# A change to a kernel

A Trainium2 kernel in raw Bass. Each change is traced through the code before it is run; then its result is given, and at the end why.

## The inputs

From the reference program:

~~~python
kernel_name = 'mk_gnn_resnorm_d1_gnn_r8_9aa351'
~~~

The reference program's inputs, by name, type and shape:

~~~text
x: float32 [4096, 512]
src: int32 [131072]
dst: int32 [131072]
edge_attr_8: float32 [131072, 8]
L0_gnn_Wq: float32 [512, 512]
L0_gnn_bq: float32 [512]
L0_gnn_Wk: float32 [512, 512]
L0_gnn_bk: float32 [512]
L0_gnn_Wv: float32 [512, 512]
L0_gnn_bv: float32 [512]
L0_gnn_Wo: float32 [512, 512]
L0_gnn_bo: float32 [512]
L0_gnn_ln1_g: float32 [512]
L0_gnn_ln1_b: float32 [512]
L0_gnn_ln2_g: float32 [512]
L0_gnn_ln2_b: float32 [512]
L0_gnn_W1: float32 [512, 1024]
L0_gnn_b1: float32 [1024]
L0_gnn_W2: float32 [1024, 512]
L0_gnn_b2: float32 [512]
~~~

## The kernel

This version passes the check below. Parts that the changes do not touch are left out, as marked.

~~~python
from contextlib import ExitStack
import concourse.bass as bass
from concourse import mybir
F32 = mybir.dt.float32
BF16 = mybir.dt.bfloat16
I32 = mybir.dt.int32
ALU = mybir.AluOpType
ACT = mybir.ActivationFunctionType
AX = mybir.AxisListType
P = 128
HEADS = 8
GROUP = 8
SUB = GROUP // 2
STREAMS = 8
REC = 12
LO = 64
# ... lines 17 to 19 left out
TINY = 1.0e-30
RESET_AT = 400
NO_COL = 1 << 20
def layer_kernel(nc, x, src, dst, edge_bias, Wq, bq, Wk, bk, Wv, bv, Wo, bo, ln1_g, ln1_b,
                 ln2_g, ln2_b, W1, b1, W2, b2, out):
    L, C = x.shape
    E = src.shape[0]
    HID = W1.shape[1]
    D = C // HEADS
    NT = L // P
    KT = C // P
    HT = HID // P
    HI = L // LO
    COLS = E // P
    STEPS = COLS // STREAMS
    SPI = STEPS // NT
# ... lines 36 to 43 stand in the diff
    records = nc.dram_tensor("records", [NBLK * GROUP, REC], F32, kind="Internal").ap()
    row_info = nc.dram_tensor("row_info", [L, 4], F32, kind="Internal").ap()
    row_key = nc.dram_tensor("row_key", [L], F32, kind="Internal").ap()
    rows_ranked = nc.dram_tensor("rows_ranked", [L, 4], F32, kind="Internal").ap()
    n_groups = nc.dram_tensor("n_groups", [1, NT], I32, kind="Internal").ap()
    qx = nc.dram_tensor("qx", [L, 2 * C], F32, kind="Internal").ap()
    kv = nc.dram_tensor("kv", [L, 2 * C], F32, kind="Internal").ap()
    blocks = records.rearrange("(n g) r -> n (g r)", g=GROUP)
    with ExitStack() as ctx:
        def sb(name, shape, dt=F32):
            return ctx.enter_context(nc.sbuf_tensor(name, shape, dt))
        def sem(name):
            return ctx.enter_context(nc.semaphore(name))
        region_a = sb("region_a", [P, 2 * GROUP * 2 * C])
        KV = [region_a[:, h * GROUP * 2 * C:(h + 1) * GROUP * 2 * C].rearrange("p (s c) -> p s c", s=GROUP)
              for h in range(2)]
        edge_sb = region_a[:, 0:COLS * HEADS]
        at = COLS * HEADS
        src_f, hi_f, lo_f = (region_a[:, at + i * COLS:at + (i + 1) * COLS] for i in range(3))
        int_a, int_b, dst_i = (region_a[:, at + i * COLS:at + (i + 1) * COLS].bitcast(I32) for i in range(3, 6))
        x_in = region_a[:, COLS * (HEADS + 6):COLS * (HEADS + 6) + C]
        region_b = sb("region_b", [P, KT * C + KT * HID + HT * C])
        Wqkv = region_b[:, 0:3 * KT * C].rearrange("p (w k n) -> p w k n", w=3, k=KT)
        keys_all = region_b[:, 3 * KT * C:3 * KT * C + L]
# ... lines 68 to 74 stand in the diff
            pos_c[0] += words
            return v
        srcb = [part(STREAMS * P) for _ in range(2)]
        hib = [part(STREAMS * P)[0:HI, :] for _ in range(2)]
        hitT = [part(STREAMS * P)[0:HI, :] for _ in range(2)]
        sel = part(STREAMS * LO)
        eq = part(STREAMS * P // 2).bitcast(BF16)
        table_sb = part(STREAMS * LO)[0:HI, :]
        qx_row, kv_row = part(2 * C), part(2 * C)
        z1, zT1 = part(C), part(C)
        greater = part(L // 2).bitcast(BF16)
        used_sort = pos_c[0]
        pos_c[0] = 0
        q_w, x_w, stage = part(C), part(C), part(2 * C)
        acc, att, attT = part(C), part(C), part(C)
# ... lines 90 to 96 stand in the diff
        lo_oh = [sb(f"lo_oh{i}", [P, STREAMS, LO], BF16) for i in range(2)]
        rank_w = sb("rank_w", [P, STREAMS])
        base_w = sb("base_w", [P, STREAMS])
        pos_i = [sb(f"pos_i{i}", [P, STREAMS], I32) for i in range(2)]
        iota_i = sb("iota_i", [P, P], I32)
        iota_f = sb("iota_f", [P, P])
        part_i = sb("part_i", [P, 1], I32)
        part_f = sb("part_f", [P, 1])
# ... lines 105 to 110 stand in the diff
        hist = sb("hist", [HI, STREAMS, LO])
        start_tab = sb("start_tab", [HI, STREAMS, LO])
        deg = sb("deg", [HI, LO])
        deg_i = sb("deg_i", [HI, LO], I32)
        nb_i = sb("nb_i", [HI, LO], I32)
# ... lines 116 to 119 left out
        rid_i = sb("rid_i", [HI, LO], I32)
# ... lines 121 to 126 left out
        rank_i = sb("rank_i", [P, RPP], I32)
# ... lines 128 to 130 left out
        ng_i = sb("ng_i", [NT, 1], I32)
        bias3 = sb("bias3", [1, 3 * C])
        bias2 = sb("bias2", [1, 2 * C])
        ln1_cols = sb("ln1_cols", [P, 2, KT])
        ln2_cols = sb("ln2_cols", [P, 2, KT])
# ... lines 136 to 138 left out
        mv = sb("mv", [P, 2])
        std = sb("std", [P, 1])
        rstd = sb("rstd", [P, 1])
        perm = sb("perm", [P, NT + 1])
        row_w = sb("row_w", [P, 4])
        idx = [sb(f"idx{i}", [P, 1], I32) for i in range(2)]
        out_idx = sb("out_idx", [P, 1], I32)
        rec = [sb(f"rec{i}", [P, GROUP, REC]) for i in range(2)]
        sc = [sb(f"sc{i}", [P, GROUP + 1, HEADS]) for i in range(2)]
        pr = [sb(f"pr{i}", [P, GROUP + 1, HEADS]) for i in range(2)]
        m_run = sb("m_run", [P, HEADS])
        m_new = sb("m_new", [P, HEADS])
        l_run = sb("l_run", [P, HEADS])
        l_sum = sb("l_sum", [P, HEADS])
        l_inv = sb("l_inv", [P, HEADS])
        bank = [ctx.enter_context(nc.psum_tensor(f"bank{i}", [P, 512], F32)) for i in range(8)]
        count_ps = bank[0][0:HI, :]
# ... lines 156 to 162 stand in the diff
            table_cleared keys_ready turned turned_sb turned_out onehots_free onehots_ready hist_done prefix_in
# ... lines 164 to 171 stand in the diff
        SRCB = [S["srcb0"], S["srcb1"]]
# ... lines 173 to 201 stand in the diff
            sp.dma_start(dst_i, dst.rearrange("(p c) -> p c", p=P)).then_inc(S["edges_loaded"], 16)
            sp.dma_start(edge_sb, edge_bias.rearrange("(p c) h -> p (c h)", p=P)).then_inc(S["edges_loaded"], 16)
# ... lines 204 to 209 left out
            for w, b in enumerate((bq, bk, bv)):
                sp.dma_start(bias3[:, w * C:(w + 1) * C], b.rearrange("(a n) -> a n", a=1)).then_inc(S["weights_loaded"], 16)
            for w, b in enumerate((bo, b2)):
                sp.dma_start(bias2[:, w * C:(w + 1) * C], b.rearrange("(a n) -> a n", a=1)).then_inc(S["weights_loaded"], 16)
# ... lines 214 to 229 left out
            sp.dma_start(keys_all, row_key.rearrange("(a n) -> a n", a=1).broadcast_to([P, L])).then_inc(S["keys_loaded"], 16)
# ... lines 231 to 233 left out
            def load_chunks(st, b):
                sp.wait_ge(S["srcb_used"], st + 1)
                sp.dma_start(srcb[b], chunk[bass.ds(st, 1), :].broadcast_to([P, STREAMS * P])).then_inc(SRCB[b], 16)
                sp.dma_start(hib[b], chunk_hi[bass.ds(st, 1), :].broadcast_to([HI, STREAMS * P])).then_inc(SRCB[b], 16)
# ... lines 238 to 240 left out
            with sp.Fori(0, NT) as it:
                sp.wait_ge(S["x_loaded"], it * 16 + 16)
                sp.dma_start(qx[bass.ts(it, P), C:2 * C], x_in).then_inc(S["x_out"], 16)
# ... lines 244 to 254 left out
                sp.sem_inc(S["sp_held"], 1)
                sp.dma_start(qx[bass.ts(it, P), 0:C], qx_row[:, 0:C]).then_inc(S["qkv_out"], 16)
                sp.dma_start(kv[bass.ts(it, P), :], kv_row).then_inc(S["qkv_out"], 16)
            sp.wait_ge(S["x_out"], 16 * NT)
            sp.wait_ge(S["phase1_pe"], 1)
            sp.wait_ge(S["phase1_dve"], 1)
            sp.dma_start(Wo_sb, Wo.rearrange("(k p) n -> p k n", p=P)).then_inc(S["weights2"], 16)
            sp.dma_start(W1_sb, W1.rearrange("(k p) n -> p k n", p=P)).then_inc(S["weights2"], 16)
            sp.dma_start(W2_sb, W2.rearrange("(k p) n -> p k n", p=P)).then_inc(S["weights2"], 16)
# ... lines 264 to 269 left out
            with sp.Fori(0, NT) as t:
                sp.wait_ge(S["row_used"], t)
                sp.dma_start(row_w[:, :], rows_ranked[bass.ts(t, P), :]).then_inc(S["row_loaded"], 16)
        @block.gpsimd
        def _(pool):
            def hold(semaphore, value):
                pool.wait_ge(semaphore, value)
                pool.sem_inc(S["pool_held"], 1)
            pool.iota(iota_i[:, :], pattern=[[1, P]], base=0, channel_multiplier=0).then_inc(S["consts_a"], 1)
            pool.iota(part_i[:, :], pattern=[[0, 1]], base=0, channel_multiplier=1).then_inc(S["consts_a"], 1)
            pool.iota(rid_i[:, :], pattern=[[1, LO]], base=0, channel_multiplier=LO).then_inc(S["consts_a"], 1)
            pool.memset(pad_rec[:, :, 0:HEADS], PAD_BIAS).then_inc(S["pad_ready"], 1)
            pool.memset(pad_rec[:, :, HEADS:HEADS + 1].bitcast(I32), NO_COL).then_inc(S["pad_ready"], 1)
            pool.memset(pad_rec[:, :, HEADS + 1:REC], 0.0).then_inc(S["pad_ready"], 1)
            pool.memset(rec_w[0][:, :, HEADS + 1:REC], 0.0).then_inc(S["consts_c"], 1)
            pool.memset(rec_w[1][:, :, HEADS + 1:REC], 0.0).then_inc(S["consts_c"], 1)
            pool.memset(region_a[:, COLS * (HEADS + 6) + C:], 0.0).then_inc(S["consts_c"], 1)
            pool.wait_ge(S["consts_c"], 3)
            pool.wait_ge(S["table_cleared"], 16 * (NBLK * GROUP // (P * PADN)))
            with pool.Fori(0, NT) as it:
                for j in range(SPI):
                    hold(S["pos_ready"], it * SPI + j + 1)
                    hold(S["rec_ready"], it * SPI + j + 1)
# ... lines 293 to 301 left out
            pool.wait_ge(S["qkv_out"], 32 * NT)
            pool.wait_ge(S["x_out"], 16 * NT)
# ... lines 304 to 342 stand in the diff
                    pool.sem_clear(range(DMA_COUNTS[0].num, DMA_COUNTS[-1].num + 1))
                    pool.reg_mov(n_rec, 0)
                    pool.reg_mov(since, 0)
                    pool.drain().then_inc(S["restarted"], 1)
            with pool.Fori(0, NT) as t:
                n = load_count(pool, t)
                hold(S["row_loaded"], t * 16 + 16)
# ... lines 350 to 369 stand in the diff
            for i in range(max(NT - 2, 0), NT):
                pool.wait_ge(S["out_ready"], i + 1)
                pool.indirect_dma_start(out, bass.IndirectOffsetOnAxis(ap=out_idx[:, 0:1], axis=0),
                                        out_w, None).then_inc(S["out_sent"], 16)
            hold(S["rec_loaded"], pool.snap(n_rec) * 16)
            pool.wait_ge(S["out_sent"], 16 * NT)
        @block.scalar
        def _(act):
            for i, to in enumerate((qx_row, kv_row)):
                for b0 in range(0, TB, 4):
                    w = min(4, TB - b0) * P
                    act.wait_ge(S["turned"], i * ((TB + 3) // 4) + b0 // 4 + 1)
                    last = act.copy(to[:, b0 * P:b0 * P + w], bank[2 * i + b0 // 4][:, 0:w])
                last.then_inc(S["turned_sb"], 1)
# ... lines 384 to 387 left out
            with act.Fori(0, NT) as it:
                def table(j):
# ... lines 390 to 392 left out
                    act.copy(table_sb, count_ps).then_inc(S["table_ready"], 1)
                def fill(j):
                    st = it * SPI + j
                    act.wait_ge(SCAT[j % 2], (it * (SPI // 2) + j // 2) * 16 * STREAMS)
                    act.copy(rec_w[j % 2][:, :, 0:HEADS],
                             edge_sb[:, bass.ds(st * (STREAMS * HEADS), STREAMS * HEADS)].rearrange("p (s h) -> p s h", s=STREAMS)
                             )
                    act.copy(rec_w[j % 2][:, :, HEADS:HEADS + 1].rearrange("p s o -> p (s o)").bitcast(I32),
# ... lines 401 to 404 left out
                act.activation(std[:, :], mv[:, 1:2], ACT.Sqrt, bias=eps_t[:, :]).then_inc(S["std1"], 1)
                act.wait_ge(S["z1_turned"], it + 1)
                for c in range(KT):
                    last = act.activation(zT1[:, c * P:(c + 1) * P], turn_ps[:, c * P:(c + 1) * P], ACT.Identity,
                                          bias=ln1_cols[:, 1, c:c + 1], scale=ln1_cols[:, 0, c:c + 1])
                last.then_inc(S["z1_sb"], 1)
# ... lines 411 to 414 left out
                for w, to in enumerate((qx_row[:, 0:C], kv_row[:, 0:C], kv_row[:, C:2 * C])):
                    act.wait_ge(S["qkv_done"], it * 3 + w + 1)
                    act.activation(to, qkv_ps[w][:, :], ACT.Copy, scale=SCALE if w == 0 else 1.0).then_inc(S["qkv_sb"], 1)
            act.drain()
# ... lines 419 to 432 stand in the diff
            def turn_z2(k):
                act.wait_ge(S["stats_mid"], k)
                act.activation(std[:, :], mv[:, 1:2], ACT.Sqrt, bias=eps_t[:, :]).then_inc(S["std_mid"], 1)
                act.wait_ge(S["z2_turned"], k)
                for c in range(KT):
                    last = act.activation(z2T[:, c * P:(c + 1) * P], turn_ps[:, c * P:(c + 1) * P], ACT.Identity,
                                          bias=ln2_cols[:, 1, c:c + 1], scale=ln2_cols[:, 0, c:c + 1])
                last.then_inc(S["z2_sb"], 1)
            def hidden(k):
                act.wait_ge(S["h_done"], k)
                for c in range(HT):
                    ps = h_ps[c // 4][:, (c % 4) * P:(c % 4 + 1) * P]
                    act.activation(th[:, c * P:(c + 1) * P], ps, ACT.Tanh, bias=b1_half[:, c:c + 1], scale=0.5)
                    last = act.activation(hb[:, c * P:(c + 1) * P], ps, ACT.Identity, bias=b1_half[:, c:c + 1], scale=0.5)
                last.then_inc(S["h_act"], 1)
            def final(k):
                act.wait_ge(S["stats_end"], k)
                act.activation(std[:, :], mv[:, 1:2], ACT.Sqrt, bias=eps_t[:, :]).then_inc(S["std_end"], 1)
            with act.Fori(0, NT) as t:
                n = load_count(act, t)
                act.wait_ge(S["stage_loaded"], t * 16 + 16)
# ... lines 454 to 459 stand in the diff
                        turn_z2(t)
                    act.wait_ge(S["wo_done"], t)
                    act.wait_ge(S["s_ready"], t)
                    act.copy(x_w, stage[:, C:2 * C]).then_inc(S["x_ready"], 1)
# ... lines 464 to 472 stand in the diff
            final(NT)
        @block.vector
        def _(dve):
            def hold(semaphore, value):
                dve.wait_ge(semaphore, value)
                dve.sem_inc(S["dve_held"], 1)
            dve.wait_ge(S["consts_a"], 3)
            dve.tensor_copy(iota_f[:, :], iota_i[:, :])
            dve.tensor_copy(part_f[:, :], part_i[:, :])
            dve.tensor_copy(rid_f[:, :], rid_i[:, :])
            dve.memset(zeros_bf[:, :], 0.0)
            dve.memset(ones[:, :], 1.0)
# ... lines 485 to 490 stand in the diff
            dve.wait_ge(S["src_loaded"], 16)
            dve.tensor_copy(src_f, int_a)
            dve.tensor_scalar(int_b, int_a, LO.bit_length() - 1, None, ALU.arith_shift_right)
# ... lines 494 to 501 left out
            def one_hots(b, c0):
                dve.tensor_tensor(hi_oh[b][:, :, :], hi_f[:, bass.ds(c0, STREAMS)].unsqueeze(2).broadcast_to([P, STREAMS, HI]),
                                  iota_f[:, 0:HI].unsqueeze(1).broadcast_to([P, STREAMS, HI]), ALU.is_equal)
                return dve.tensor_tensor(lo_oh[b][:, :, :], lo_f[:, bass.ds(c0, STREAMS)].unsqueeze(2).broadcast_to([P, STREAMS, LO]),
                                         iota_f[:, 0:LO].unsqueeze(1).broadcast_to([P, STREAMS, LO]), ALU.is_equal)
# ... lines 507 to 513 left out
            dve.tensor_reduce(deg[:, :], hist[:, :, :].rearrange("h s l -> h l s"), AX.X, ALU.add)
# ... lines 515 to 543 left out
            def hits(b, n):
                dve.wait_ge(SRCB[b], n * 32)
                dve.tensor_scalar(hitT[b], hib[b], part_f[0:HI, 0:1], None, ALU.is_equal).then_inc(S["hit_ready"], 1)
            hits(0, 1)
            with dve.Fori(0, NT) as it:
                def step(j):
# ... lines 550 to 559 left out
                    for s in range(STREAMS):
                        last = dve.scalar_tensor_tensor(eq[:, s * P:(s + 1) * P], srcb[b][:, s * P:(s + 1) * P],
                                                        src_f[:, bass.ds(st * STREAMS + s, 1)], tri[:, :],
                                                        ALU.is_equal, ALU.mult, accum_out=rank_w[:, s:s + 1])
                    last.then_inc(S["srcb_used"], 1)
                    dve.wait_ge(S["g_done"], st + 1)
                    dve.tensor_tensor(sel, sel_ps[b][:, :], lo_oh[b][:, :, :].rearrange("p s l -> p (s l)"), ALU.mult).then_inc(S["sel_free"], 1)
                    dve.drain()
                    dve.tensor_reduce(base_w[:, :], sel.rearrange("p (s l) -> p s l", s=STREAMS), AX.X, ALU.add)
                    dve.drain()
                    dve.wait_ge(SCAT[b], (it * (SPI // 2) + j // 2) * 16 * STREAMS)
                    dve.tensor_tensor(pos_i[b][:, :], base_w[:, :], rank_w[:, :], ALU.add).then_inc(S["pos_ready"], 1)
# ... lines 572 to 575 left out
                dve.bn_aggr(mv[:, :], stats[:, :]).then_inc(S["stats1"], 1)
                dve.tensor_scalar(greater, keys_all, key_col[:, bass.ds(it, 1)], 0.0, ALU.is_gt, ALU.add,
                                  accum_out=rank_f[:, bass.ds(it, 1)])
                dve.wait_ge(S["std1"], it + 1)
                dve.reciprocal(rstd[:, :], std[:, :])
                dve.drain()
                dve.wait_ge(S["z1_turned"], it)
                dve.tensor_scalar(z1, x_in, mv[:, 0:1], rstd[:, 0:1], ALU.subtract, ALU.mult).then_inc(S["z1_ready"], 1)
# ... lines 584 to 589 left out
            dve.tensor_reduce(ng_f[:, :], ranked_sb[:, :, 3], AX.X, ALU.max)
            dve.drain()
# ... lines 592 to 602 stand in the diff
                    dve.reg_add(n_resets, n_resets, 1)
                    dve.drain().then_inc(S["quiet"], 1)
                    hold(S["restarted"], dve.snap(n_resets))
                    for r in loads:
# ... lines 607 to 655 stand in the diff
                dve.wait_ge(std_sem, k)
                dve.reciprocal(rstd[:, :], std[:, :])
                dve.drain()
            def residual(k):
                dve.wait_ge(S["wo_done"], k)
                dve.wait_ge(S["x_ready"], k)
                dve.bn_stats(stats[:, :], wo_ps[:, :])
                norm_parts(S["stats_mid"], S["std_mid"], k)
                dve.tensor_scalar(z2, wo_ps[:, :], mv[:, 0:1], rstd[:, 0:1], ALU.subtract, ALU.mult).then_inc(S["z2_ready"], 1)
                dve.tensor_tensor(s_w, wo_ps[:, :], x_w, ALU.add).then_inc(S["s_ready"], 1)
            def silu(k):
                dve.wait_ge(S["h_act"], k)
                dve.scalar_tensor_tensor(hT, th, 1.0, hb, ALU.add, ALU.mult).then_inc(S["h_ready"], 1)
            def last_norm(k):
                dve.wait_ge(S["y_done"], k)
                dve.bn_stats(stats[:, :], y_ps[:, :])
                norm_parts(S["stats_end"], S["std_end"], k)
                dve.wait_ge(S["out_sent"], dve.snap(n_out) * 16)
                dve.reg_add(n_out, n_out, 1)
# ... lines 675 to 708 stand in the diff
        @block.tensor
        def _(pe):
            pe.wait_ge(S["keys_ready"], 1)
            for i, of in enumerate((src_f, hi_f)):
                for b in range(TB):
                    last = pe.transpose(bank[2 * i + b // 4][:, (b % 4) * P:(b % 4 + 1) * P], of[:, b * P:(b + 1) * P], ident[:, :])
                    if b % 4 == 3 or b == TB - 1:
                        last.then_inc(S["turned"], 1)
            pe.wait_ge(S["turned_sb"], 2)
            pe.matmul(count_ps, zeros_bf[:, 0:HI], zeros_bf[:, :], start=True, stop=True)
            pe.sem_inc(S["onehots_free"], 2)
            pe.sem_inc(S["srcb_used"], 2)
            def count(b):
                for s in range(STREAMS):
                    last = pe.matmul(count_ps[:, s * LO:(s + 1) * LO], hi_oh[b][:, s, :], lo_oh[b][:, s, :],
                                     start=False, stop=True, skip_group_check=True)
                return last
# ... lines 726 to 730 left out
            pe.sem_inc(S["hist_done"], 1)
# ... lines 732 to 737 left out
            pe.sem_inc(S["sel_free"], 1)
            with pe.Fori(0, NT) as it:
                def step(j):
# ... lines 741 to 745 left out
                    for s in range(STREAMS):
                        last = pe.matmul(sel_ps[b][:, s * LO:(s + 1) * LO], hitT[b][:, s * P:(s + 1) * P],
                                         table_sb[:, s * LO:(s + 1) * LO], start=True, stop=True)
                    last.then_inc(S["g_done"], 1)
                    pe.wait_ge(S["oh1_ready"], st + 1)
                    count(b).then_inc(S["counted1"], 1)
                def project(w):
                    pe.wait_ge(S["qkv_sb"], it * 3)
                    pe.matmul(qkv_ps[w][:, :], ones[:, :], bias3[:, w * C:(w + 1) * C], start=True, stop=False)
                    for c in range(KT):
                        last = pe.matmul(qkv_ps[w][:, :], zT1[:, c * P:(c + 1) * P], Wqkv[:, w, c, :],
                                         start=False, stop=c == KT - 1)
                    last.then_inc(S["qkv_done"], 1)
                step(0)
                pe.wait_ge(S["z1_ready"], it + 1)
                for c in range(KT):
                    last = pe.transpose(turn_ps[:, c * P:(c + 1) * P], z1[:, c * P:(c + 1) * P], ident[:, :])
                last.then_inc(S["z1_turned"], 1)
# ... lines 764 to 771 left out
            pe.sem_inc(S["phase1_pe"], 1)
            pe.wait_ge(S["qkv_sb"], 3 * NT)
# ... lines 774 to 794 stand in the diff
                    last = pe.transpose(turn_ps[:, c * P:(c + 1) * P], att[:, c * P:(c + 1) * P], ident[:, :])
                last.then_inc(S["att_turned"], 1)
                pe.matmul(wo_ps[:, :], ones[:, :], bias2[:, 0:C], start=True, stop=False)
                pe.wait_ge(S["x_ready"], k)
                pe.matmul(wo_ps[:, :], ident[:, :], x_w, start=False, stop=False)
                pe.wait_ge(S["att_sb"], k)
                for c in range(KT):
                    last = pe.matmul(wo_ps[:, :], attT[:, c * P:(c + 1) * P], Wo_sb[:, c, :], start=False, stop=c == KT - 1)
                last.then_inc(S["wo_done"], 1)
            def up(k):
                pe.wait_ge(S["z2_ready"], k)
                for c in range(KT):
                    last = pe.transpose(turn_ps[:, c * P:(c + 1) * P], z2[:, c * P:(c + 1) * P], ident[:, :])
                last.then_inc(S["z2_turned"], 1)
                pe.wait_ge(S["z2_sb"], k)
                for m in range(HT):
                    for c in range(KT):
                        last = pe.matmul(h_ps[m // 4][:, (m % 4) * P:(m % 4 + 1) * P], W1_sb[:, c, m * P:(m + 1) * P],
                                         z2T[:, c * P:(c + 1) * P], start=c == 0, stop=c == KT - 1)
                last.then_inc(S["h_done"], 1)
            def down(k):
                pe.matmul(y_ps[:, :], ones[:, :], bias2[:, C:2 * C], start=True, stop=False)
                pe.wait_ge(S["s_ready"], k)
                pe.matmul(y_ps[:, :], ident[:, :], s_w, start=False, stop=False)
                pe.wait_ge(S["h_ready"], k)
                for m in range(HT):
                    last = pe.matmul(y_ps[:, :], hT[:, m * P:(m + 1) * P], W2_sb[:, m, :], start=False, stop=m == HT - 1)
                last.then_inc(S["y_done"], 1)
# ... lines 823 to 828 stand in the diff
                        up(t)
# ... lines 830 to 836 stand in the diff
_INS = ["x", "src", "dst", "edge_attr_8"] + ["L0_gnn_" + n for n in (
    "Wq", "bq", "Wk", "bk", "Wv", "bv", "Wo", "bo", "ln1_g", "ln1_b", "ln2_g", "ln2_b", "W1", "b1", "W2", "b2")]
# ... lines 839 to 854 left out
~~~

## The check

Each version is built for the chip and then run in the instruction-level simulator with its race detector on. The run must end, and the outputs must be finite and agree with the reference within bounds. A version can fail by a data race, a semaphore race, a deadlock, NaN or inf, wrong values, a read of memory that it has not written, or a refusal by the build. The simulator fills memory that was never written with NaN and refuses most reads of bytes that still belong to an earlier tile.

## Change 1, to the kernel above

~~~diff
--- before.py
+++ after.py
@@ -36,8 +36,10 @@
     TB = COLS // P
     RPP = L // P
     NBLK = E // GROUP + 2 * L
+    SH = GROUP * HEADS
     PADN = 96
     SCALE = float(D) ** -0.5
+    assert 2 * SH == P
     assert SPI % 2 == 0 and SPI * NT == STEPS and (NBLK * GROUP) % (P * PADN) == 0
     srcT = nc.dram_tensor("srcT", [COLS, P], F32, kind="Internal").ap()
     hiT = nc.dram_tensor("hiT", [COLS, P], F32, kind="Internal").ap()
@@ -68,7 +70,7 @@
         Wo_sb = region_b[:, 0:KT * C].rearrange("p (k n) -> p k n", k=KT)
         W1_sb = region_b[:, KT * C:KT * C + KT * HID].rearrange("p (k n) -> p k n", k=KT)
         W2_sb = region_b[:, KT * C + KT * HID:].rearrange("p (k n) -> p k n", k=HT)
-        region_c = sb("region_c", [P, 12800])
+        region_c = sb("region_c", [P, 13440])
         pos_c = [0]
         def part(words):
             v = region_c[:, pos_c[0]:pos_c[0] + words]
@@ -90,7 +92,8 @@
         s_w, z2, z2T, out_w = part(C), part(C), part(C), part(C)
         th, hb, hT = part(HID), part(HID), part(HID)
         prods = part(GROUP * C).rearrange("p (s c) -> p s c", s=GROUP)
-        assert max(used_sort, pos_c[0]) <= 12800
+        scT_sb, vT_sb = part(P), part(C)
+        assert max(used_sort, pos_c[0]) <= 13440
         pad_rec = sb("pad_rec", [P, PADN, REC])
         rec_w = [sb(f"rec_w{i}", [P, STREAMS, REC]) for i in range(2)]
         hi_oh = [sb(f"hi_oh{i}", [P, STREAMS, HI], BF16) for i in range(2)]
@@ -105,6 +108,9 @@
         ident = sb("ident", [P, P])
         tri = sb("tri", [P, P])
         triT = sb("triT", [P, P])
+        fold = sb("fold", [P, SH])
+        part_half = sb("part_half", [P, 1])
+        half_i = sb("half_i", [P, 1], I32)
         ones = sb("ones", [1, P])
         zeros_bf = sb("zeros_bf", [P, STREAMS * LO], BF16)
         eps_t = sb("eps_t", [P, 1])
@@ -156,7 +162,8 @@
         sel_ps = [bank[1], bank[6]]
         turn_ps = bank[2]
         qkv_ps = bank[3:6]
-        pv_ps = bank[0:2]
+        scT_ps, sc_ps = bank[0][:, 0:P], bank[0][:, P:P + SH]
+        vT_ps, acc_ps = bank[1], bank[7]
         wo_ps, y_ps = bank[3], bank[4]
         h_ps = bank[5:7]
         names = """kv00 kv01 kv10 kv11 rec_loaded src_loaded edges_loaded weights_loaded consts_a pad_ready
@@ -164,8 +171,9 @@
             prefix_out info_ready info_out keys_loaded srcb0 srcb1 srcb_used hit_ready g_done sel_free oh1_ready
             counted1 table_ready pos_ready rec_ready scat0 scat1 x_loaded stats1 std1 z1_ready z1_turned z1_sb x_out
             qkv_done qkv_sb qkv_out rank_ready ranked ranked_loaded ng_ready ng_out phase1_dve phase1_act
-            phase1_pe weights2 row_loaded row_used stage_loaded q_ready x_ready idx_set bias_used0 bias_used1
-            sc0 sc1 ex0 ex1 pv00 pv01 pv10 pv11 pe00 pe01 pe10 pe11 pv_free0 pv_free1 att_ready att_turned
+            phase1_pe weights2 row_loaded row_used stage_loaded q_ready x_ready idx_set bias_used prods_ready scT_ready
+            scT_sb_ready sc_summed sc_ready p_ready v_dve v_act summed0 summed1 vT_sb_ready acc_ready acc_taken
+            att_ready att_turned
             att_sb wo_done z2_ready z2_turned z2_sb h_done h_act h_ready y_done out_ready out_sent consts_c
             q_used s_ready quiet restarted pool_held dve_held sp_held stats_end stats_mid std_end std_mid""".split()
         S = {n: sem(n) for n in names}
@@ -173,29 +181,30 @@
         SCAT = [S["scat0"], S["scat1"]]
         DMA_COUNTS = [S[n] for n in ("kv00", "kv01", "kv10", "kv11", "rec_loaded")]
         KVS = [[S["kv00"], S["kv01"]], [S["kv10"], S["kv11"]]]
-        PVS = [[S["pv00"], S["pv01"]], [S["pv10"], S["pv11"]]]
-        PES = [[S["pe00"], S["pe01"]], [S["pe10"], S["pe11"]]]
-        SC, EX = [S["sc0"], S["sc1"]], [S["ex0"], S["ex1"]]
-        BIAS_USED = [S["bias_used0"], S["bias_used1"]]
-        PV_FREE = [S["pv_free0"], S["pv_free1"]]
+        SUMMED = [S["summed0"], S["summed1"]]
         block = ctx.enter_context(nc.Block())
         def load_count(eng, t):
             return eng.value_load(n_groups[0:1, bass.ds(t, 1)], min_val=1, max_val=NBLK)
-        def tile_groups(eng, n, half, between=None, after=None, reset=None):
-            half(0, first=True)
+        def tile_groups(eng, n, f, body, between=None, after=None, reset=None):
+            body(f, first=True, more=n > 1, at_reset=False)
             if between:
                 between()
             with eng.If(n > 1):
-                half(1, first=False)
+                body(1 - f, first=False, more=n > 2, at_reset=True)
             if after:
                 after()
             with eng.If(n > 2):
                 with eng.Fori(1, (n + 1) // 2) as i:
                     if reset:
                         reset()
-                    half(0, first=False)
-                    with eng.If(i * 2 + 1 < n):
-                        half(1, first=False)
+                    body(f, first=False, more=n > i * 2 + 1, at_reset=False)
+                    with eng.If(n > i * 2 + 1):
+                        body(1 - f, first=False, more=n > i * 2 + 2, at_reset=True)
+        def by_half(eng, groups, tile):
+            with eng.If(eng.snap(groups) % 2 > 0):
+                tile(1)
+            with eng.Else():
+                tile(0)
         @block.sync
         def _(sp):
             sp.dma_start(int_a, src.rearrange("(p c) -> p c", p=P)).then_inc(S["src_loaded"], 16)
@@ -304,39 +313,41 @@
             pool.wait_ge(S["phase1_dve"], 1)
             pool.wait_ge(S["phase1_act"], 1)
             pool.wait_ge(S["ng_out"], 16)
-            used = [pool.alloc_register(f"pool_used{h}") for h in range(2)]
+            groups = pool.alloc_register("pool_groups")
             n_rec = pool.alloc_register("pool_recs")
             n_idx = pool.alloc_register("pool_idx")
             n_out = pool.alloc_register("pool_outs")
             since = pool.alloc_register("pool_since")
             n_resets = pool.alloc_register("pool_resets")
-            for r in (*used, n_rec, n_idx, n_out, since, n_resets):
+            for r in (groups, n_rec, n_idx, n_out, since, n_resets):
                 pool.reg_mov(r, 0)
             def load_records(h):
                 pool.reg_add(n_rec, n_rec, 1)
                 pool.indirect_dma_start(rec[h][:, :, :].rearrange("p s r -> p (s r)"), None, blocks,
                                         bass.IndirectOffsetOnAxis(ap=idx[h][:, 0:1], axis=0)).then_inc(S["rec_loaded"], 16)
-            def half(h, first):
-                u = pool.snap(used[h])
+            def body(h, first, more, at_reset):
+                g = pool.snap(groups)
                 k = pool.snap(n_idx)
                 hold(S["rec_loaded"], pool.snap(n_rec) * 16)
                 for a in range(2):
-                    hold(PES[h][a], u)
+                    hold(SUMMED[a], g)
                     for s in range(a * SUB, (a + 1) * SUB):
                         pool.indirect_dma_start(KV[h][:, s, :], None, kv,
                                                 bass.IndirectOffsetOnAxis(ap=rec[h][:, s, HEADS:HEADS + 1].bitcast(I32), axis=0),
                                                 bounds_check=L - 1, oob_is_err=False).then_inc(KVS[h][a], 16)
-                pool.tensor_scalar(idx[1 - h][:, :], idx[h][:, :], 1.0, row_w[:, 2:3], ALU.add, ALU.min).then_inc(S["idx_set"], 1)
-                pool.reg_add(n_idx, n_idx, 1)
-                pool.reg_add(used[h], used[h], 1)
+                pool.reg_add(groups, groups, 1)
                 if h == 0:
                     pool.reg_add(since, since, 1)
-                hold(S["idx_set"], k + 1)
-                hold(BIAS_USED[1 - h], pool.snap(used[1 - h]))
-                load_records(1 - h)
+                with pool.If(more):
+                    pool.tensor_scalar(idx[1 - h][:, :], idx[h][:, :], 1.0, row_w[:, 2:3], ALU.add, ALU.min).then_inc(S["idx_set"], 1)
+                    pool.reg_add(n_idx, n_idx, 1)
+                    hold(S["idx_set"], k + 1)
+                    hold(S["bias_used"], g + 1)
+                    load_records(1 - h)
             def reset():
                 with pool.If(pool.snap(since) > RESET_AT):
                     pool.reg_add(n_resets, n_resets, 1)
+                    hold(S["rec_loaded"], pool.snap(n_rec) * 16)
                     hold(S["quiet"], pool.snap(n_resets))
                     pool.drain()
                     pool.dma_reset(range(DMA_COUNTS[0].num, DMA_COUNTS[-1].num + 1))
@@ -350,20 +361,23 @@
                 hold(S["x_ready"], t)
                 pool.indirect_dma_start(stage, None, qx,
                                         bass.IndirectOffsetOnAxis(ap=row_w[:, 0:1].bitcast(I32), axis=0)).then_inc(S["stage_loaded"], 16)
-                hold(S["rec_loaded"], pool.snap(n_rec) * 16)
-                k = pool.snap(n_idx)
-                pool.tensor_copy(idx[0][:, :], row_w[:, 1:2].bitcast(I32)).then_inc(S["idx_set"], 1)
-                pool.reg_add(n_idx, n_idx, 1)
-                hold(S["idx_set"], k + 1)
-                hold(BIAS_USED[0], pool.snap(used[0]))
-                load_records(0)
+                def first_records(f):
+                    k = pool.snap(n_idx)
+                    pool.tensor_copy(idx[f][:, :], row_w[:, 1:2].bitcast(I32)).then_inc(S["idx_set"], 1)
+                    pool.reg_add(n_idx, n_idx, 1)
+                    hold(S["idx_set"], k + 1)
+                    hold(S["bias_used"], pool.snap(groups))
+                    load_records(f)
                 def send():
                     with pool.If(t > 1):
                         hold(S["out_ready"], pool.snap(n_out) + 1)
                         pool.reg_add(n_out, n_out, 1)
                         pool.indirect_dma_start(out, bass.IndirectOffsetOnAxis(ap=out_idx[:, 0:1], axis=0),
                                                 out_w, None).then_inc(S["out_sent"], 16)
-                tile_groups(pool, n, half, between=send, reset=reset)
+                def tile(f):
+                    first_records(f)
+                    tile_groups(pool, n, f, body, between=send, reset=reset)
+                by_half(pool, groups, tile)
                 hold(S["stage_loaded"], t * 16 + 16)
                 hold(S["idx_set"], pool.snap(n_idx))
                 pool.engine_nop().then_inc(S["row_used"], 1)
@@ -419,14 +433,38 @@
             act.mul(b1_half[:, :], b1_col[:, :], 0.5).then_inc(S["phase1_act"], 1)
             act.drain()
             act.wait_ge(S["ng_out"], 16)
-            used = [act.alloc_register(f"act_used{h}") for h in range(2)]
-            for r in used:
+            groups = act.alloc_register("act_groups")
+            n_scT = act.alloc_register("act_scT")
+            n_vT = act.alloc_register("act_vT")
+            for r in (groups, n_scT, n_vT):
                 act.reg_mov(r, 0)
-            def half(h, first):
-                u = act.snap(used[h])
-                act.wait_ge(SC[h], u + 1)
-                act.activation(pr[h][:, :, :], sc[h][:, :, :], ACT.Exp).then_inc(EX[h], 1)
-                act.reg_add(used[h], used[h], 1)
+            def take_scT():
+                n = act.snap(n_scT)
+                act.wait_ge(S["scT_ready"], n + 1)
+                act.copy(scT_sb, scT_ps).then_inc(S["scT_sb_ready"], 1)
+                act.reg_add(n_scT, n_scT, 1)
+            def take_vT():
+                n = act.snap(n_vT)
+                act.wait_ge(SUMMED[1], n + 2)
+                act.wait_ge(S["acc_ready"], n)
+                act.copy(vT_sb, vT_ps[:, :]).then_inc(S["vT_sb_ready"], 1)
+                act.reg_add(n_vT, n_vT, 1)
+            def body(h, first, more, at_reset):
+                g = act.snap(groups)
+                if not first:
+                    take_vT()
+                act.wait_ge(S["sc_ready"], g + 1)
+                act.activation(pr[h][:, :, :], sc[h][:, :, :], ACT.Exp).then_inc(S["p_ready"], 1)
+                act.drain()
+                for s in range(SUB, GROUP):
+                    for hd in range(HEADS):
+                        v = KV[h][:, s, C + hd * D:C + (hd + 1) * D]
+                        last = act.activation(v, v, ACT.Copy, scale=pr[h][:, s, hd:hd + 1])
+                    if s == SUB:
+                        with act.If(more):
+                            take_scT()
+                last.then_inc(S["v_act"], 1)
+                act.reg_add(groups, groups, 1)
             def turn_att(k):
                 act.wait_ge(S["att_turned"], k)
                 act.copy(attT, turn_ps[:, :]).then_inc(S["att_sb"], 1)
@@ -454,6 +492,9 @@
                 act.wait_ge(S["q_used"], t)
                 act.copy(q_w, stage[:, 0:C]).then_inc(S["q_ready"], 1)
                 with act.If(t > 0):
+                    take_vT()
+                take_scT()
+                with act.If(t > 0):
                     turn_att(t)
                 def between():
                     with act.If(t > 0):
@@ -464,9 +505,10 @@
                 def after():
                     with act.If(t > 0):
                         hidden(t)
-                tile_groups(act, n, half, between, after)
+                by_half(act, groups, lambda f: tile_groups(act, n, f, body, between, after))
                 with act.If(t > 0):
                     final(t)
+            take_vT()
             turn_att(NT)
             turn_z2(NT)
             hidden(NT)
@@ -485,6 +527,11 @@
             dve.memset(ones_lo[:, :], 1.0)
             dve.memset(eps_t[:, :], EPS)
             dve.drain()
+            dve.tensor_scalar(half_i[:, :], part_i[:, :], 1, None, ALU.arith_shift_right)
+            dve.drain()
+            dve.tensor_copy(part_half[:, :], half_i[:, :])
+            dve.drain()
+            dve.tensor_scalar(fold[:, :], iota_f[:, 0:SH], part_half[:, 0:1], None, ALU.is_equal)
             dve.tensor_scalar(ident[:, :], iota_f[:, :], part_f[:, 0:1], None, ALU.is_equal)
             dve.tensor_scalar(tri[:, :], iota_f[:, :], part_f[:, 0:1], None, ALU.is_lt)
             dve.tensor_scalar(triT[:, :], iota_f[:, :], part_f[:, 0:1], None, ALU.is_gt)
@@ -592,11 +639,13 @@
             dve.tensor_scalar(ng_i[:, :], ng_f[:, :], 1.0, None, ALU.max).then_inc(S["ng_ready"], 1)
             dve.wait_ge(S["ng_out"], 16)
             dve.wait_ge(S["qkv_out"], 32 * NT)
-            used = [dve.alloc_register(f"dve_used{h}") for h in range(2)]
+            groups = dve.alloc_register("dve_groups")
+            n_prods = dve.alloc_register("dve_prods")
+            n_acc = dve.alloc_register("dve_acc")
             loads = [dve.alloc_register(f"dve_loads{h}") for h in range(2)]
             n_out = dve.alloc_register("dve_outs")
             n_resets = dve.alloc_register("dve_resets")
-            for r in (*used, *loads, n_out, n_resets):
+            for r in (groups, n_prods, n_acc, *loads, n_out, n_resets):
                 dve.reg_mov(r, 0)
             def reset():
                 with dve.If(dve.snap(loads[0]) > RESET_AT):
@@ -607,49 +656,54 @@
                         dve.reg_mov(r, 0)
             def heads(ap):
                 return ap.rearrange("p (h d) -> p h d", h=HEADS)
-            def rescale(h, u):
-                dve.tensor_tensor(heads(acc), heads(acc), pr[h][:, GROUP, :].unsqueeze(2).broadcast_to([P, HEADS, D]), ALU.mult)
+            def products(h):
+                n = dve.snap(n_prods)
+                loaded = dve.snap(loads[h]) * (16 * SUB) + 16 * SUB
+                dve.wait_ge(S["scT_ready"], n)
                 for a in range(2):
-                    hold(PES[h][a], u)
-                dve.drain()
-                dve.tensor_tensor(acc, acc, pv_ps[h][:, :], ALU.add).then_inc(PV_FREE[h], 1)
-                dve.drain()
-            def half(h, first):
-                u = dve.snap(used[h])
-                loaded = dve.snap(loads[h]) * (16 * SUB) + 16 * SUB
+                    dve.wait_ge(KVS[h][a], loaded)
+                    last = dve.tensor_tensor(prods[:, a * SUB:(a + 1) * SUB, :], KV[h][:, a * SUB:(a + 1) * SUB, 0:C],
+                                             q_w.unsqueeze(1).broadcast_to([P, SUB, C]), ALU.mult)
+                last.then_inc(S["prods_ready"], 1)
+                dve.reg_add(n_prods, n_prods, 1)
+                dve.reg_add(loads[h], loads[h], 1)
+            def add_sum():
+                n = dve.snap(n_acc)
+                dve.wait_ge(S["acc_ready"], n + 1)
+                dve.tensor_tensor(acc, acc, acc_ps[:, :], ALU.add).then_inc(S["acc_taken"], 1)
+                dve.reg_add(n_acc, n_acc, 1)
+            def body(h, first, more, at_reset):
+                g = dve.snap(groups)
+                with dve.If(more):
+                    if at_reset:
+                        reset()
+                    products(1 - h)
                 s_all = sc[h][:, 0:GROUP, :]
-                for a in range(2):
-                    part_kv = KV[h][:, a * SUB:(a + 1) * SUB, 0:C]
-                    prod = prods[:, a * SUB:(a + 1) * SUB, :]
-                    dve.wait_ge(KVS[h][a], loaded)
-                    dve.tensor_tensor(prod, part_kv, q_w.unsqueeze(1).broadcast_to([P, SUB, C]), ALU.mult)
-                    dve.drain()
-                    dve.tensor_reduce(sc[h][:, a * SUB:(a + 1) * SUB, :], prod.rearrange("p s (h d) -> p s h d", h=HEADS), AX.X, ALU.add)
-                dve.drain()
-                dve.tensor_tensor(s_all, s_all, rec[h][:, :, 0:HEADS], ALU.add).then_inc(BIAS_USED[h], 1)
+                dve.wait_ge(S["sc_summed"], g + 1)
+                dve.tensor_tensor(s_all, sc_ps.rearrange("p (s h) -> p s h", s=GROUP), rec[h][:, :, 0:HEADS], ALU.add).then_inc(S["bias_used"], 1)
                 dve.drain()
                 dve.tensor_reduce(m_new[:, :], s_all.rearrange("p s h -> p h s"), AX.X, ALU.max)
                 dve.drain()
                 dve.tensor_tensor(m_new[:, :], m_new[:, :], m_run[:, :], ALU.max)
                 dve.drain()
                 dve.tensor_tensor(s_all, s_all, m_new[:, :].unsqueeze(1).broadcast_to([P, GROUP, HEADS]), ALU.subtract)
-                dve.tensor_tensor(sc[h][:, GROUP, :], m_run[:, :], m_new[:, :], ALU.subtract).then_inc(SC[h], 1)
+                dve.tensor_tensor(sc[h][:, GROUP, :], m_run[:, :], m_new[:, :], ALU.subtract).then_inc(S["sc_ready"], 1)
                 dve.drain()
                 dve.tensor_copy(m_run[:, :], m_new[:, :])
                 if not first:
-                    rescale(1 - h, dve.snap(used[1 - h]))
-                dve.wait_ge(EX[h], u + 1)
-                for a in range(2):
-                    part_kv = KV[h][:, a * SUB:(a + 1) * SUB, C:2 * C].rearrange("p s (h d) -> p s h d", h=HEADS)
-                    dve.tensor_tensor(part_kv, part_kv,
-                                      pr[h][:, a * SUB:(a + 1) * SUB, :].unsqueeze(3).broadcast_to([P, SUB, HEADS, D]),
-                                      ALU.mult).then_inc(PVS[h][a], 1)
+                    add_sum()
+                dve.wait_ge(S["p_ready"], g + 1)
+                part_kv = KV[h][:, 0:SUB, C:2 * C].rearrange("p s (h d) -> p s h d", h=HEADS)
+                dve.tensor_tensor(part_kv, part_kv,
+                                  pr[h][:, 0:SUB, :].unsqueeze(3).broadcast_to([P, SUB, HEADS, D]),
+                                  ALU.mult).then_inc(S["v_dve"], 1)
                 dve.tensor_reduce(l_sum[:, :], pr[h][:, 0:GROUP, :].rearrange("p s h -> p h s"), AX.X, ALU.add)
                 dve.tensor_tensor(l_run[:, :], l_run[:, :], pr[h][:, GROUP, :], ALU.mult)
                 dve.drain()
                 dve.tensor_tensor(l_run[:, :], l_run[:, :], l_sum[:, :], ALU.add)
-                dve.reg_add(used[h], used[h], 1)
-                dve.reg_add(loads[h], loads[h], 1)
+                dve.tensor_tensor(heads(acc), heads(acc), pr[h][:, GROUP, :].unsqueeze(2).broadcast_to([P, HEADS, D]), ALU.mult)
+                dve.drain()
+                dve.reg_add(groups, groups, 1)
             def norm_parts(stats_sem, std_sem, k):
                 dve.drain()
                 dve.bn_aggr(mv[:, :], stats[:, :]).then_inc(stats_sem, 1)
@@ -675,34 +729,35 @@
                 dve.tensor_copy(out_idx[:, :], perm[:, bass.ds(k, 1)].bitcast(I32))
                 dve.tensor_scalar(out_w, y_ps[:, :], mv[:, 0:1], rstd[:, 0:1], ALU.subtract, ALU.mult)
                 dve.drain().then_inc(S["out_ready"], 1)
+            def finish():
+                add_sum()
+                dve.tensor_scalar(l_inv[:, :], l_run[:, :], TINY, None, ALU.max)
+                dve.drain()
+                dve.reciprocal(l_inv[:, :], l_inv[:, :])
+                dve.drain()
+                dve.tensor_tensor(heads(att), heads(acc), l_inv[:, :].unsqueeze(2).broadcast_to([P, HEADS, D]), ALU.mult).then_inc(S["att_ready"], 1)
             with dve.Fori(0, NT) as t:
                 n = load_count(dve, t)
+                hold(S["q_ready"], t + 1)
+                by_half(dve, groups, products)
+                with dve.If(t > 0):
+                    finish()
                 dve.drain()
                 dve.memset(m_run[:, :], FLOOR)
                 dve.memset(l_run[:, :], 0.0)
                 dve.memset(acc, 0.0)
                 dve.drain()
-                hold(S["q_ready"], t + 1)
                 def between():
                     with dve.If(t > 0):
                         residual(t)
                 def after():
                     with dve.If(t > 0):
                         silu(t)
-                tile_groups(dve, n, half, between, after, reset)
+                by_half(dve, groups, lambda f: tile_groups(dve, n, f, body, between, after))
                 dve.drain().then_inc(S["q_used"], 1)
                 with dve.If(t > 0):
                     last_norm(t)
-                with dve.If(n % 2 > 0):
-                    rescale(0, dve.snap(used[0]))
-                with dve.Else():
-                    rescale(1, dve.snap(used[1]))
-                dve.tensor_scalar(l_inv[:, :], l_run[:, :], TINY, None, ALU.max)
-                dve.drain()
-                dve.reciprocal(l_inv[:, :], l_inv[:, :])
-                dve.drain()
-                dve.wait_ge(S["att_turned"], t)
-                dve.tensor_tensor(heads(att), heads(acc), l_inv[:, :].unsqueeze(2).broadcast_to([P, HEADS, D]), ALU.mult).then_inc(S["att_ready"], 1)
+            finish()
             residual(NT)
             silu(NT)
             last_norm(NT)
@@ -774,21 +829,50 @@
             pe.wait_ge(S["sel_free"], STEPS + 1)
             pe.wait_ge(S["weights2"], 48)
             pe.wait_ge(S["ng_out"], 16)
-            used = [pe.alloc_register(f"pe_used{h}") for h in range(2)]
-            for r in used:
+            groups = pe.alloc_register("pe_groups")
+            n_scT = pe.alloc_register("pe_scT")
+            n_acc = pe.alloc_register("pe_acc")
+            for r in (groups, n_scT, n_acc):
                 pe.reg_mov(r, 0)
-            for h in range(2):
-                pe.sem_inc(PV_FREE[h], 1)
-            def half(h, first):
-                u = pe.snap(used[h])
-                pe.wait_ge(PV_FREE[h], u + 1)
+            for a in range(2):
+                pe.sem_inc(SUMMED[a], 1)
+            pe.sem_inc(S["bias_used"], 1)
+            prod_cols = prods.rearrange("p s (h j i) -> p i (s h) j", h=HEADS, j=2)
+            def sum_d():
+                n = pe.snap(n_scT)
+                pe.wait_ge(S["prods_ready"], n + 1)
+                for i in range(D // 2):
+                    last = pe.matmul(scT_ps, prod_cols[:, i], ident[:, :], start=i == 0, stop=i == D // 2 - 1,
+                                     is_transpose=True)
+                last.then_inc(S["scT_ready"], 1)
+                pe.wait_ge(S["sc_ready"], n)
+                pe.wait_ge(S["scT_sb_ready"], n + 1)
+                pe.matmul(sc_ps, scT_sb, fold[:, :], start=True, stop=True).then_inc(S["sc_summed"], 1)
+                pe.reg_add(n_scT, n_scT, 1)
+            def turn_sum():
+                n = pe.snap(n_acc)
+                pe.wait_ge(S["vT_sb_ready"], n + 1)
+                pe.wait_ge(S["acc_taken"], n)
+                for c in range(KT):
+                    last = pe.transpose(acc_ps[:, c * P:(c + 1) * P], vT_sb[:, c * P:(c + 1) * P], ident[:, :])
+                last.then_inc(S["acc_ready"], 1)
+                pe.reg_add(n_acc, n_acc, 1)
+            def body(h, first, more, at_reset):
+                g = pe.snap(groups)
+                if not first:
+                    turn_sum()
+                with pe.If(more):
+                    sum_d()
+                pe.wait_ge(S["vT_sb_ready"], g)
                 for a in range(2):
-                    pe.wait_ge(PVS[h][a], u + 1)
+                    pe.wait_ge(S["v_act"] if a else S["v_dve"], g + 1)
                     for s in range(a * SUB, (a + 1) * SUB):
-                        last = pe.matmul(pv_ps[h][:, :], ident[:, :], KV[h][:, s, C:2 * C],
-                                         start=s == 0, stop=s == GROUP - 1)
-                    last.then_inc(PES[h][a], 1)
-                pe.reg_add(used[h], used[h], 1)
+                        for c in range(KT):
+                            last = pe.matmul(vT_ps[:, c * P:(c + 1) * P], KV[h][:, s, C + c * P:C + (c + 1) * P], ident[:, :],
+                                             start=s == 0 and c == 0, stop=s == GROUP - 1, is_transpose=True,
+                                             skip_group_check=True)
+                    last.then_inc(SUMMED[a], 1)
+                pe.reg_add(groups, groups, 1)
             def out_proj(k):
                 pe.wait_ge(S["att_ready"], k)
                 for c in range(KT):
@@ -823,6 +907,9 @@
             with pe.Fori(0, NT) as t:
                 n = load_count(pe, t)
                 with pe.If(t > 0):
+                    turn_sum()
+                sum_d()
+                with pe.If(t > 0):
                     out_proj(t)
                 def between():
                     with pe.If(t > 0):
@@ -830,7 +917,8 @@
                 def after():
                     with pe.If(t > 0):
                         down(t)
-                tile_groups(pe, n, half, between, after)
+                by_half(pe, groups, lambda f: tile_groups(pe, n, f, body, between, after))
+            turn_sum()
             out_proj(NT)
             up(NT)
             down(NT)
~~~

### Trace

1. The diff, in order.
   - Constants: `SH = GROUP * HEADS` = 64, with `2 * SH == P`.
   - `region_c` grows from 12800 to 13440 words for `scT_sb` (P) and `vT_sb` (C).
   - New `fold`, `part_half`, `half_i`.
   - PSUM: `scT_ps` and `sc_ps` are columns 0:128 and 128:192 of bank 0; `vT_ps` is bank 1; `acc_ps` is bank 7.
   - Semaphores: the per-half sets give way to `bias_used`, `prods_ready`, `scT_ready`, `scT_sb_ready`, `sc_summed`, `sc_ready`, `p_ready`, `v_dve`, `v_act`, `summed0/1`, `vT_sb_ready`, `acc_ready`, `acc_taken`.
   - `tile_groups` takes a starting half `f`; `by_half` picks it from the parity of `groups`.
   - Pool: the next record is fetched only if `more`; `reset` gains a `rec_loaded` hold; `first_records(f)` is new.
   - ACT: takes scT and vT out of PSUM, and scales V slots 4 to 7.
   - DVE: `products` runs one group ahead; `add_sum` and `finish` are new.
   - PE: `sum_d`, `turn_sum`, and transposed V sums.

2. Sizes. The parts are 11C + 3·HID + 8C. With C = 512 (the `[P, 512]` banks take `[P, C]`) and the old 12800, HID = 1024: 9728 + 3072 = 12800. Adding 128 + 512 gives 13440, which matches. Growth is about 2.5 KiB plus `fold`, 256 bytes. region_a, region_b and region_c take 64, 40 and 52.5 KiB, well under about 208 KiB.

3. Is the score arithmetic right? D = 64, so `prods.rearrange("p s (h j i) -> p i (s h) j", ...)` has i = 32 and, per i, 128 columns at stride 32. The 32 transposes into `scT_ps` sum over i, leaving row 2·(s,h)+j. `fold[p, c]` is 1 where c = p >> 1. `pe.matmul(sc_ps, scT_sb, fold)` gives [edge row, 64], adding the two j halves. The result is the full dot product. `half_i`, `part_half` and `fold` have drains between them, and PE starts after `keys_ready`.

4. Does an fp32 transpose accumulate? The Trainium skill's PSUM page gives the never-adding rule for 1- and 2-byte transposes, and says an fp32 one does set the written bits. For `vT_ps`, only s = 0, c = 0 has `start`; it clears the whole bank's bits, so c = 1..3 first overwrite and later s add. Nothing else on PE starts in bank 1 between. What the builder says of a transpose with `start=False` is not shown.

5. Record reuse. `bias_used` starts at 1 (PE) and DVE adds one per group. At g = 0, Pool asks 1 to fill `rec[1-f]`; at g = 1 it asks 2, meaning group 0's bias was read. In general g + 1 means group g − 1 is done, the last user of `rec[1-h]`. `first_records` asks `groups`, covering group G − 2. PE's increment precedes any DVE increment, because DVE's first needs `sc_summed` from PE. The removed outer `rec_loaded` hold is replaced: every fetched record has a body that waits for it, since the fetch is now under `more`.

6. KV reuse. `hold(SUMMED[a], g)`: SUMMED begins at 1, so g means groups 0..g−2 are summed. KV[h] was last used by g − 2. Closed.

7. Reset. At trip i, Pool has issued groups 0..2i−1. DVE checks in `body(1 - f, ..., at_reset=True)` of group 2i−1 before `products(f)`, having taken the same groups. `since` and `loads[0]` count alike for both values of f. The pending record is awaited before the clear. Consistent.

8. Deadlock, middle group g.
   - DVE posts `prods_ready` g+2, then waits `sc_summed` g+1, already issued in body g−1.
   - PE does `turn_sum` (needs vT_sb_ready g, which ACT gives at the head of its body g), then the transposes, then waits `sc_ready` g+1 and `scT_sb_ready` g+2.
   - ACT reaches `take_scT` after exp and the first scaled slot.
   - DVE's `add_sum` needs `turn_sum`, which precedes `sum_d` on PE.
   - No cycle. At the tile edge, ACT copies q, takes vT, takes scT; PE does turn_sum, sum_d, out_proj; DVE does products, finish. These orders agree.

9. Removed `dve.wait_ge(S["att_turned"], t)`: does `att` lose its guard? `residual` of the previous tile waited `wo_done`, which PE posts after turning that `att`. Closed.

10. `vT_ps`: ACT reads after SUMMED[1] n+2; PE rewrites after `vT_sb_ready` g. `acc_ps`: rewritten only after `acc_taken` n. Both banks have one user at a time. ACT has `act.drain()` between the exp and its `scale=pr[...]` reads.

11. Bank 0 holds two tensors. Who touches it at once? DVE reads it with `dve.tensor_tensor(s_all, sc_ps.rearrange(...), rec...)`, guarded by `sc_summed` g+1. PE writes it with the 32 transposes to `scT_ps`, guarded only by `pe.wait_ge(S["prods_ready"], n + 1)`. The wait that follows DVE's read, `pe.wait_ge(S["sc_ready"], n)`, stands after those transposes and protects only the `sc_ps` matmul.

12. First tile with n > 1, by hand. DVE: `products(f)` posts prods_ready = 1. PE: `sum_d` with n = 0, then sc_summed = 1, then body(f): `sum_d` with n = 1 waits prods_ready 2. DVE body(f): `products(1-f)` waits scT_ready 1 and posts prods_ready = 2, then with sc_summed ≥ 1 reads `sc_ps`. That same increment to 2 releases PE's 32 transposes into columns 0:128 of bank 0. Neither side waits for the other: DVE's read posts `bias_used`, which PE never waits on, and `sc_ready` comes too late.

13. Could another chain order them? The later transposes follow the `sc_ps` matmul on PE, but DVE's read follows that too, so the two are siblings. ACT's `take_scT` follows the transposes. In the middle trip `turn_sum` asks for `vT_sb_ready` of group g−1 and `acc_taken` n, both before group g's read. Nothing closes it. The bytes are disjoint (0:512 against 512:768 per partition), but both use all four quadrants of bank 0. The skill's PSUM page says a TensorE write and a VectorE read of one bank and quadrant collide even at disjoint columns, and must be guarded by bank.

14. Weighing. Values, counts, slots and order of waits hold elsewhere. The fault met first is the bank 0 overlap in the first tile with a second group, released by the very increment that DVE's read follows. Unknown is whether the detector judges by bank or by bytes; by bytes this version would likely pass. The forecast is a data race of the PSUM bank kind.

Verdict before the run: it fails with a data race (chance of passing: 39 in 100).

### Result

The version failed with a data race.

~~~text
PsumBankConflict: PSUM bank conflict (core 0): PE WRITE(bank0) and the earlier DVE READ(bank0) both use PSUM bank 0, partitions 0-31, and nothing orders them: the earlier instruction is DVE instruction #2260 and engine PE is only synchronized with DVE instructions through #2259.
Prior Instruction I-2920 : DVE TensorTensor wait:S[sc_summed]>=R[DVE_tmp_2916] out=[dt.float32@sc0_set:[[72, 128], [1, 64]]] in=[dt.float32@bank0_set+128:[[512, 128], [1, 64]], dt.float32@rec0_set:[[96, 128], [12, 8], [1, 8]]] op=AluOpType.add  update:S[bias_used]++1
Current Instruction I-4000 :  PE Matmult wait:S[prods_ready]>=R[PE_tmp_3997] out=[dt.float32@bank0_set:[[512, 128], [1, 128]]] in=[dt.float32@ident_set:[[128, 128], [1, 128]], dt.float32@region_c_set+8704:[[13440, 128], [32, 128]]] start_tensor_calc=True stop_tensor_calc=False is_transpose=True tile_size=(128, 128) tile_position=(0, 0) 
~~~

## Trying a fix

Steps 11 to 13 found this fault: I-2920 is DVE's `sc_ps` read and I-4000 is PE's first `scT_ps` transpose, both in bank 0. A repair can order that read before the transposes; the existing `sc_ready` wait does so if placed ahead of them, and no bank is free.

~~~diff
--- before.py
+++ after.py
@@ -842,9 +842,9 @@
                 n = pe.snap(n_scT)
                 pe.wait_ge(S["prods_ready"], n + 1)
+                pe.wait_ge(S["sc_ready"], n)
                 for i in range(D // 2):
                     last = pe.matmul(scT_ps, prod_cols[:, i], ident[:, :], start=i == 0, stop=i == D // 2 - 1,
                                      is_transpose=True)
                 last.then_inc(S["scT_ready"], 1)
-                pe.wait_ge(S["sc_ready"], n)
                 pe.wait_ge(S["scT_sb_ready"], n + 1)
                 pe.matmul(sc_ps, scT_sb, fold[:, :], start=True, stop=True).then_inc(S["sc_summed"], 1)
~~~

`sc_ready` at n follows DVE's read of group n - 1, so bank 0 passes from DVE to PE, ACT, PE and DVE in turn. DVE posts it before `add_sum`, needing only the earlier `sc_summed`, and ACT reaches `take_scT` after the same count, so no cycle arises. No count or space changes. The remaining risk is a second fault in the transposed sums or the reset, hidden until now; a pass is likelier. Chance of passing: 83 in 100.

The patched version passed the check.

The pass confirms that `sc_ready` ahead of the transposes orders them behind DVE's read; the patched version was not run on a chip. It cures the fault, giving up the overlap with DVE's maximum and subtractions too: `bias_used` at n + 1 would order the read more tightly. The forecast's "needing only the earlier `sc_summed`" is false: under `more`, `products` first waits on `scT_ready` and `KVS`.

## Why change 1 failed

The rule comes from the checker and the Trainium skill's PSUM page: a TensorE write beside a VectorE read in one bank and quadrant collides even at disjoint columns, with status 1004 and mostly wrong read data. On a chip the fault would show whenever the two accesses overlap in time; neither version was run on one. Before the change, `PV_FREE` and `PES` kept PE and DVE apart on bank 0, which held one tensor in this phase.

The trace in hindsight. The forecast was right. Steps 11 and 12 decided it. Step 13 has one false clause: "both before group g's read". `acc_taken` n does come before it, but `vT_sb_ready` at g comes from ACT and nothing orders it with that read, so the conclusion that it closes nothing stands. Step 3's "PE starts after `keys_ready`" rests partly on left-out lines. The result settles step 14's doubt: the checker judges by bank. It also settles step 4's, since the build took the `start=False` transposes and the patched version keeps them.

To carry over. When a change packs two PSUM tensors into one bank, check every cross-engine pair that shares a 32-partition quadrant of that bank, whatever the columns, and check that the wait ordering the consumer's read stands before the producer's next write to that bank and quadrant, not only before the write to the columns that were read.
